# A change to a kernel

A Trainium2 kernel in raw Bass. Each change is traced through the code before it is run; then its result is given, and at the end why.

## The inputs

From the reference program:

~~~python
kernel_name = 'mk_seq_preln_d2_jaxref_r8_ba61b9'
~~~

The reference program's inputs, by name, type and shape:

~~~text
L0_attn_x: float32 [4, 1024, 128]
L0_attn_wq: float32 [128, 128]
L0_attn_bq: float32 [128]
L0_attn_wk: float32 [128, 128]
L0_attn_bk: float32 [128]
L0_attn_wv: float32 [128, 128]
L0_attn_bv: float32 [128]
L0_attn_wo: float32 [128, 128]
L0_attn_bo: float32 [128]
L0_ffn_Wqkv: float32 [6, 128, 3072]
L0_ffn_q_scale: float32 [6, 64]
L0_ffn_k_scale: float32 [6, 64]
L0_ffn_Wo: float32 [6, 1024, 128]
L0_ffn_ln_g: float32 [6, 128]
L0_ffn_ln_b: float32 [6, 128]
L0_ffn_W1: float32 [6, 128, 682]
L0_ffn_b1: float32 [6, 682]
L0_ffn_W2: float32 [6, 341, 128]
L0_ffn_b2: float32 [6, 128]
L1_attn_W_Q: float32 [128, 128]
L1_attn_W_K: float32 [128, 128]
L1_attn_W_V: float32 [128, 128]
L1_attn_W_O: float32 [128, 128]
L1_ffn_g1: float32 [128]
L1_ffn_g2: float32 [128]
L1_ffn_Wq: float32 [128, 128]
L1_ffn_Wkc: float32 [32, 128]
L1_ffn_Wvc: float32 [32, 128]
L1_ffn_Wo: float32 [128, 128]
L1_ffn_Wr: float32 [8, 128]
L1_ffn_expert_bias: float32 [8]
L1_ffn_sW1: float32 [128, 128]
L1_ffn_sW2: float32 [128, 128]
L1_ffn_sW3: float32 [128, 128]
L1_ffn_eW1: float32 [8, 128, 128]
L1_ffn_eW2: float32 [8, 128, 128]
L1_ffn_eW3: float32 [8, 128, 128]
~~~

## The kernel

This version passes the check below. Parts that the changes do not touch are left out, as marked.

~~~python
from collections import defaultdict
from contextlib import ExitStack
from itertools import cycle
import numpy as np
import concourse.bass as bass
from concourse import mybir
F32 = mybir.dt.float32
F32R = mybir.dt.float32r
BF16 = mybir.dt.bfloat16
U32 = mybir.dt.uint32
I32 = mybir.dt.int32
ACT = mybir.ActivationFunctionType
ALU = mybir.AluOpType
AX = mybir.AxisListType
P = 128
D = 128
BATCH, SEQ = 4, 1024
TILES = SEQ // P
NT = BATCH * TILES
BANK = 512
CHUNKS = SEQ // BANK
TPB = BANK // P
HEADS_PER_UNIT = 4
ROWS = P // HEADS_PER_UNIT
EPS_LN, EPS_RMS = 1e-5, 1e-6
PAUSE1, PAUSE2, CLOSED, ENDING, PREPARE = 2, 4, 3, 16, 24
MASKED = -1.0e30
DEPTH, LHEADS, LDIM, WINDOW = 6, 16, 64, 32
# ... lines 29 to 34 stand in the diff
ROUNDS, LAGS = 12, (0, 14, 23, 29)
FED_EVERY, OPENING_EVERY, PREPARING_EVERY = (3, 0), (4, 2), (6, 4)
FBLOCKS = [(k, min(P, FF - k)) for k in range(0, FF, P)]
DHEADS, DDIM = 4, 32
EXPERTS = 8
# ... lines 40 to 43 left out
    def wait_ge(self, semaphore, value):
        if value > self.passed.get(semaphore.name, 0):
            self.passed[semaphore.name] = value
            self.engine.wait_ge(semaphore, value)
class Tally:
    def __init__(self, semaphore):
        self.semaphore, self.count = semaphore, 0
    def step(self):
        self.count += 1
        return self.semaphore, 1
    def now(self):
        return self.semaphore, self.count
# ... lines 56 to 62 left out
        self.banks = [psum[:, n, :] for n in range(8)]
        self.filled = [self.semaphore(f"bank{n}_filled") for n in range(8)]
        self.emptied = [self.semaphore(f"bank{n}_emptied") for n in range(8)]
        self.fills = [0] * 8
        self.chain = Tally(self.semaphore("vector_chain"))
# ... lines 68 to 74 left out
        self.mean_var = self.sb(scope, "mean_var", [2, TILES, 2])
        self.spread = self.sb(scope, "spread", [2, TILES, 2])
# ... lines 77 to 84 left out
    def sb(self, scope, name, shape, dt=F32):
        return scope.enter_context(self.nc.sbuf_tensor(name, [P] + list(shape), dt))
    def place(self, order, rings):
        number, slot, counts = {}, {}, {}
        for step in order:
# ... lines 90 to 105 left out
        loaded, ones_set, turned = (self.semaphore(n) for n in ("dma_constants", "ones_set", "constants_cast"))
# ... lines 107 to 123 left out
        e, q, chain, mo = self.nc.vector, self.vector, self.chain, self.moments[:, slot]
# ... lines 125 to 127 left out
    def norm_root(self, slot, rms=False):
        e, q, chain = self.nc.vector, self.vector, self.chain
# ... lines 130 to 142 left out
    def norm_apply(self, slot, src, dst, done, rms=False):
        e, q, chain = self.nc.vector, self.vector, self.chain
# ... lines 145 to 153 left out
    def inverse_root(self, dst, src, tmp, done=None):
        e, q, chain = self.nc.vector, self.vector, self.chain
# ... lines 156 to 177 left out
def bcast(ap, axis, n):
    shape = list(ap.shape)
    return ap.unsqueeze(axis).to_broadcast(shape[:axis] + [n] + shape[axis:])
def by_tile(bank):
    return bank.rearrange("p (t d) -> p t d", t=TPB)
GAP, LATE, PROBS, SIDE = 6, 3, 12, -1
# ... lines 184 to 187 left out
    at = {}
    def put(slot, *step):
        at.setdefault(slot, []).append(step)
# ... lines 191 to 226 left out
    for slot in sorted(at):
        order.extend(sorted(at[slot], key=lambda step: rank.get(step[0], 4)))
    return order
def mha_stage(chip, name, w_names, biases, rot, causal, local=None):
    nc, ins, x, ident, banks = chip.nc, chip.ins, chip.x, chip.ident, chip.banks
    filled, emptied = chip.filled, chip.emptied
    dim, scale = 8, float(1.0 / np.sqrt(np.float32(8)))
# ... lines 234 to 236 left out
    number, slot = chip.place(order, dict(
        first=cycle((0, 1, 2)), **{kind: singles for kind in ("second", "weights", "turn_x", "project", "turn_k", "turn_q1",
                                                           "turn_q2", "turn_back", "turn_o", "conclude")}))
# ... lines 240 to 245 left out
    sem = chip.semaphores(name, "dma_weights dma_bias cleared top_cleared normed rotated biased zeroed k_split q_split "
                                "v_copied rounded shifted valued finished dma_blocks blocks_cast")
    with ExitStack() as scope:
        sb = lambda label, shape, dt=F32: chip.sb(scope, f"{name}_{label}", shape, dt)
# ... lines 250 to 254 left out
        prob = [sb(f"prob{n}", [BANK]) for n in range(PROBS)]
        top2 = [sb(f"top2_{n}", [TILES, CHUNKS, HEADS_PER_UNIT]) for n in range(2)]
        top = sb("top", [TILES, HEADS_PER_UNIT])
        ot, o, rsum = sb("ot", [SEQ]), sb("o", [TILES, D]), sb("rsum", [TPB, HEADS_PER_UNIT])
        w_qkv, w_out, raw = sb("w_qkv", [3 * D]), sb("w_out", [D]), sb("raw", [4, D])
        bias = sb("bias", [4 * D]) if biases else None
# ... lines 261 to 296 left out
                at, projected = slot["project", 0, tiles.stop - 1]
# ... lines 298 to 367 left out
                        q.wait_ge(sem["shifted"], i + 1)
# ... lines 369 to 515 left out
        def vector_():
# ... lines 517 to 534 left out
            for step in order:
# ... lines 536 to 561 left out
                    q.wait_ge(sem["shifted"], i - 1)
# ... lines 563 to 565 left out
                if kind == "shift":
# ... lines 567 to 572 left out
                    e.tensor_reduce(top[:, :, :], top2[i % 2][:, :, :, :].rearrange("p t c g -> p t g c"), AX.X, ALU.max,
                                    negate=True).then_inc(*chain.step())
# ... lines 575 to 579 left out
                    e.tensor_tensor(low, top[:, :, :], high.bitcast(F32), ALU.subtract).then_inc(sem["shifted"], 1)
# ... lines 581 to 610 left out
        def gpsimd_():
# ... lines 612 to 618 left out
            e.memset(qx[1][:, :, :, 3 * dim:ROWS].bitcast(F32), 0.0).then_inc(sem["cleared"], 1)
# ... lines 620 to 631 left out
            for step in order:
# ... lines 633 to 641 left out
                        q.wait_ge(sem["cleared"], 1)
# ... lines 643 to 646 left out
                if kind == "rotate":
# ... lines 648 to 652 left out
                    else:
                        q.wait_ge(sem["rounded"], 1)
                        e.tensor_tensor(kx[:, :, :, dim:2 * dim], heads(turn1, D, 2 * D), kx[:, :, :, 0:dim].bitcast(F32),
                                        ALU.subtract).then_inc(sem["k_split"], 1)
# ... lines 657 to 663 left out
                    if i:
                        q.wait_ge(sem["cleared"], 1)
                        e.memset(qx[i % 2][:, :, :, 3 * dim:3 * dim + 2].bitcast(F32), 0.0).then_inc(sem["zeroed"], 1)
                    if biases:
                        q.wait_ge(sem["normed"], i + 1)
                        e.tensor_tensor(rows(i), rows(i), bcast(bias[:, 3 * D:4 * D], 1, TILES),
                                        ALU.add).then_inc(sem["biased"], 1)
# ... lines 671 to 674 left out
        gpsimd_()
# ... lines 676 to 696 stand in the diff
    number = {place: i for i, place in enumerate(stream)}
    def put(period, time, *step):
        events.append((PERIOD * period + time, len(events), step))
# ... lines 700 to 704 left out
    for k, (moved, placed, turned) in enumerate((((-8, 1), (-8, 1.1), (-8, 2)), ((-4, 1), (1, PLACE_X), (2, 16.0)))):
# ... lines 706 to 710 left out
            put(*turned, "rest", "turn_x", 0, k, c)
# ... lines 712 to 718 stand in the diff
        begin = 4 * TILES * l
        if l:
            put(begin - 4 * TILES + FF_BEGINS + 4, 0, "load", l)
        for c, time in enumerate(PIECES["project"]):
            put(begin - 1 if l else -8, time + 1.2, "part_qk", l, c)
            put(begin - 1 if l else -8, time + 1.9, "rest_qk", l, c)
# ... lines 725 to 730 left out
        for n, part in enumerate(parts):
# ... lines 732 to 756 left out
        for n, step in enumerate(fills):
# ... lines 758 to 768 left out
        self.chip, self.sem = chip, chip.semaphores("b", "dma_small dma_qk dma_vo dma_kept entered")
# ... lines 770 to 772 left out
        self.turned = both[:, 3 * SEQ:5 * SEQ].rearrange("p (t d) -> p t d", t=TILES)
# ... lines 774 to 776 left out
        self.w_raw, self.w_v, w_o, base, scale, self.gain, self.lift, b1 = (
            both[:, int(end) - size:int(end)] for end, size in zip(ends, sizes))
        self.w_o = w_o.rearrange("p (c d) -> p c d", c=PAIRS)
        self.base_table = base.rearrange("p (t k d) -> p t k d", t=TILES, k=4)
        self.qk_scale = scale.rearrange("p (n l d) -> p n l d", n=2, l=DEPTH)
# ... lines 782 to 792 left out
        with self.chip.nc.allow_non_contiguous_dma(reason="parameters by feature, a few thousand words"):
# ... lines 794 to 803 left out
        chip, x = self.chip, self.chip.x
        e, q, chain = chip.nc.vector, chip.vector, chip.chain
# ... lines 806 to 813 left out
def local_stage(chip, local):
    nc, ins, x, y, ident, banks = chip.nc, chip.ins, chip.x, chip.y, chip.ident, chip.banks
    filled, emptied = chip.filled, chip.emptied
    window_mask, opening_mask = (chip.masks[:, 2 * P + 2 * WINDOW * k:2 * P + 2 * WINDOW * (k + 1)] for k in range(2))
    order, stream, tile = local_order()
    single = dict(turn_x=6, turn_f=6, up=6, down=6, out=7)
    paired = dict(project=0, turn=2, turn_w=2, fold=2)
    slot, ending = {}, cycle((6, 0, 1))
    for step in order:
        kind = step[0]
        if kind in ("turn_f", "up", "down") and step[1:3] == (DEPTH - 1, BATCH - 1):
# ... lines 825 to 835 left out
        elif kind in paired or kind in single and (kind != "out" or step[2] == 0):
# ... lines 837 to 839 left out
    nth, steps_of = {}, defaultdict(list)
    for step in order:
        steps_of[step[0]].append(step)
        nth[step] = len(steps_of[step[0]])
    all_of = lambda kind, i: max(nth.get((kind, i, c), 0) for c in range(4))
    earlier = lambda step, back: steps_of[step[0]][nth[step] - 1 - back][1:] if nth[step] > back else None
    number_of = lambda l, b: BATCH * l + b
    half_of = lambda l, b, h: CHUNKS * (BATCH * l + b) + h
    early = [("turn_x", 0, b, c) for b in range(2) for c in range(CHUNKS)]
# ... lines 849 to 861 stand in the diff
        w2 = [sb(f"w2_{n}", [len(FBLOCKS), D]) for n in range(2)]
        w_v, w_o = local.w_v, local.w_o
        w_vt = w_v[:, :].rearrange("p (a b) -> p a b", a=PAIRS)
        w_vo = [sb(f"w_vo{n}", [2 * PAIRS, D]) for n in range(2)]
        table = sb("table", [TILES, 4, LDIM])
        flat = x[:, :, :].rearrange("p t d -> p (t d)")
        part_of_x = [flat[:, BANK * n:BANK * (n + 1)] for n in range(8)]
        rot, prob = part_of_x[0:ROTS], [part.rearrange("p (s h k) -> p s h k", s=2, h=HPC) for part in part_of_x[ROTS:8]]
        square = [sb(f"square{n}", [BANK])[:, :] for n in range(2)]
        cross = [sb(f"cross{n}", [BANK])[:, :] for n in range(3)]
        norm = [sb(f"norm{n}", [2, 2 * LHEADS]) for n in range(2)]
        bounded = [sb(f"bounded{n}", [2 * LHEADS, 2]) for n in range(2)]
        xs_x, prev = ([sb(f"{label}{n}", [TILES, D]) for n in range(2)] for label in ("xs_x", "prev"))
        xs_f = sb("xs_f", [TILES, D])
        shifted = {what: sb(f"shifted_{what}", [TILES, D // 2]) for what in "xf"}
# ... lines 877 to 879 left out
        products = ((0, 0), (0, 1), (1, 0))
# ... lines 881 to 887 stand in the diff
        batch = lambda b: slice(TILES * b, TILES * (b + 1))
        half_batch = lambda b, h: slice(TILES * b + TPB * h, TILES * b + TPB * (h + 1))
        xst_of = lambda l, b: xst[(BATCH * l + b) % 2]
        xs_of = lambda what, k: xs_x[k % 2] if what == "x" else xs_f
        def sync_():
# ... lines 893 to 895 left out
            for step in order:
                kind = step[0]
                if kind == "load" and step[1]:
                    l = step[1]
                    q.wait_ge(sem["parted_up"], l)
# ... lines 901 to 908 left out
                    q.wait_ge(sem["parted_qk"], 4 * (l + 1))
# ... lines 910 to 920 left out
                if kind == "move":
                    l, b, what = step[1:4]
                    if what == "f":
# ... lines 924 to 927 left out
                        tiles, heads_of = slice(lo, lo + TPB), slice(lo + 1, min(lo + TPB + 1, TILES))
                    else:
                        u, tiles, heads_of = number_of(l, b), slice(0, TILES), slice(1, TILES)
# ... lines 931 to 935 left out
                    half, to = kept_y[:, 1, batch(b), :], shifted[what]
                    q.wait_ge(sem["cleared"], 4)
                    q.wait_ge(sem[f"placed_{what}"], u)
                    for lo, hi in ((0, SHIFT_CUT), (SHIFT_CUT, P - 1)):
                        e.dma_start(to[lo + 1:hi + 1, tiles, :], half[lo:hi, tiles, :]).then_inc(sem[f"dma_{what}"], 16)
                    e.dma_start(to[0:1, heads_of, :], half[P - 1:P, heads_of.start - 1:heads_of.stop - 1, :]).then_inc(
                        sem[f"dma_{what}"], 16)
                if kind == "behind":
                    k = number_of(*step[1:])
                    before, now = prev[k % 2], xs_x[k % 2]
                    q.wait_ge(sem["placed_x"], k + 1)
                    e.dma_start(before[WINDOW:P, :, :], now[0:P - WINDOW, :, :]).then_inc(sem["dma_prev"], 16)
                    e.dma_start(before[0:WINDOW, 1:TILES, :], now[P - WINDOW:P, 0:TILES - 1, :]).then_inc(sem["dma_prev"], 16)
            for c in range(4):
# ... lines 950 to 955 stand in the diff
            started = set()
            for step in order:
                kind, i = step[0], step[1] if len(step) > 1 else None
                n, use = slot.get(step, (None, None))
                if kind == "project":
                    l, b, t = stream[i]
# ... lines 962 to 964 left out
                    q.wait_ge(sem["parted_qk"], 4 * l + c + 1)
# ... lines 966 to 969 left out
                    made.then_inc(filled[n], 1)
# ... lines 971 to 977 stand in the diff
                    made.then_inc(filled[n], 1)
                if kind == "score":
                    l, b, t = stream[i]
# ... lines 981 to 985 left out
                    for odd in range(2 if step[2] == 0 else 0):
                        n, use = slot["score", i, odd]
                        half = slice(LDIM * odd, LDIM * (odd + 1))
# ... lines 989 to 995 left out
                    for p in range(4 * step[2], 4 * step[2] + 4):
                        for w in range(WPT):
# ... lines 998 to 1005 left out
                            for lo, to in spans:
                                for odd in range(2):
                                    half = slice(LDIM * odd, LDIM * (odd + 1))
# ... lines 1009 to 1022 left out
                    q.wait_ge(sem["blocked"], all_of("block", i))
# ... lines 1024 to 1077 left out
                if kind == "up":
                    l, b, c, part, f = step[1:]
                    lo, size = FBLOCKS[f]
                    q.wait_ge(sem["parted_f"], half_of(l, b, c) + 1)
                    q.wait_ge(sem["parted_up"], l + 1)
# ... lines 1083 to 1087 left out
                if kind == "down":
# ... lines 1089 to 1094 left out
                        made = e.matmul(banks[n][:, 0:D], hidden[0:size, f, P * t:P * (t + 1)],
                                        w2[l % 2][0:size, f, :], start=f == 0, stop=f == len(FBLOCKS) - 1)
# ... lines 1097 to 1102 stand in the diff
                kind, i = step[0], step[1] if len(step) > 1 else None
                n, use = slot.get(step, (None, None))
                full = kind == "empty" or kind == "turn_x" and step in early
                if kind == "empty":
                    kind, step = step[1], step[1:]
                    i, (n, use) = step[1], slot.get(step, (None, None))
                if kind == "square":
                    r, before = nth[step] - 1, earlier(step, 2)
                    n, use = slot["project", i, step[2]]
                    q.wait_ge(filled[n], use)
# ... lines 1113 to 1122 stand in the diff
                    pairs = slice(4 * (c % 2), 4 * (c % 2) + 4)
                    by_pair = banks[n].rearrange("p (a q) -> p a q", a=4)
                    q.wait_ge(filled[n], use)
                    if i > 1:
                        for odd in range(2):
                            at, scored = slot["score", i - 2, odd]
# ... lines 1129 to 1131 left out
                if kind == "part_qk":
# ... lines 1133 to 1136 left out
                        at, projected = slot["project", tile[l - 1, BATCH - 1, TILES - 1], c]
                        q.wait_ge(filled[at], projected)
                    e.copy(w_qk[0][:, columns], w_raw[:, columns]).then_inc(sem["high_qk"], 1)
                if kind == "part_up":
# ... lines 1141 to 1144 left out
                        q.wait_ge(filled[at], ended)
# ... lines 1146 to 1155 stand in the diff
                    q.wait_ge(filled[n], use)
                    if i:
                        at, summed = slot["out", i - 1, 0]
                        q.wait_ge(filled[at], summed)
                    e.copy(mixed[:, :, WINDOW * w:WINDOW * (w + 1)],
                           banks[n].rearrange("p (h q) -> p h q", h=2 * PAIRS)).then_inc(emptied[n], 1)
                if kind == "turn_x" and full:
# ... lines 1163 to 1168 left out
                    e.copy(xst[k % 2][0][:, BANK * c:BANK * (c + 1)], banks[n]).then_inc(sem["high_x"], 1)
                if kind == "turn_f" and full:
# ... lines 1171 to 1173 left out
                    q.wait_ge(sem["parted_f"], u)
                    e.activation(xnt[:, :], banks[n], ACT.Identity, bias=lift[:, l:l + 1],
                                 scale=gain[:, l:l + 1]).then_inc(emptied[n], 1)
# ... lines 1177 to 1180 left out
                    e.copy(xnt_parts[0][:, :], xnt[:, :]).then_inc(sem["high_f"], 1)
                if kind == "up" and full and step[4]:
# ... lines 1183 to 1186 left out
                    if k:
                        before = ("down", (k - 1) // (CHUNKS * BATCH), (k - 1) // CHUNKS % BATCH, (k - 1) % CHUNKS, TPB - 1)
                        at, ended = slot[before]
# ... lines 1190 to 1201 stand in the diff
                    q.wait_ge(sem["rooted"], half_of(l, b, t // TPB) + 1)
                    e.activation(xs_f[:, t, :], xs_f[:, t, :], ACT.Identity, bias=chip.spread[:, k % 2, t, 0:1],
                                 scale=chip.spread[:, k % 2, t, 1:2]).then_inc(sem["normed"], 1)
                if kind == "gelu":
                    l, b, c = step[1:]
# ... lines 1207 to 1212 stand in the diff
                at, u, tiles = k % 2, CHUNKS * k + h, slice(TPB * h, TPB * (h + 1))
                mo, mv, sd = chip.moments[:, at], chip.mean_var[:, at], chip.spread[:, at]
                root, mean, var, tmp = sd[:, tiles, 1], mv[:, tiles, 0], mv[:, tiles, 1], sd[:, tiles, 0]
# ... lines 1216 to 1218 left out
                elif part < 2 * TPB:
                    q.wait_ge(sem["norm_parts"], last * u + part - TPB + 1)
                    made = e.bn_aggr(mv[:, TPB * h + part - TPB, :], mo[:, TPB * h + part - TPB, :])
                else:
# ... lines 1223 to 1230 stand in the diff
            for step in order:
                kind, i = step[0], step[1] if len(step) > 1 else None
                n, use = slot.get(step, (None, None))
                if kind == "enter":
                    local.enter(i)
                if kind == "empty":
# ... lines 1237 to 1241 left out
                if kind == ("rest", "turn_x"):
                    l, b, c = step[1:]
                    high, low = (part[:, BANK * c:BANK * (c + 1)] for part in xst_of(l, b))
                    q.wait_ge(sem["high_x"], nth[step])
                    e.tensor_tensor(low, banks[n], high.bitcast(F32), ALU.subtract).then_inc(emptied[n], 1)
                if kind == ("rest", "turn_f"):
                    q.wait_ge(sem["high_f"], half_of(*step[1:]) + 1)
                    e.tensor_tensor(xnt_parts[1][:, :], xnt[:, :], xnt_parts[0][:, :].bitcast(F32),
                                    ALU.subtract).then_inc(sem["parted_f"], 1)
# ... lines 1251 to 1253 left out
                    q.wait_ge(sem["high_qk"], 4 * l + c + 1)
                    e.tensor_tensor(w_qk[1][:, columns], w_raw[:, columns], w_qk[0][:, columns].bitcast(F32),
                                    ALU.subtract).then_inc(sem["parted_qk"], 1)
                if kind == "rest_up":
                    q.wait_ge(sem["high_up"], step[1] + 1)
                    e.tensor_tensor(w1[1][:, :], up_raw, w1[0][:, :].bitcast(F32), ALU.subtract).then_inc(sem["parted_up"], 1)
                if kind == "rope":
# ... lines 1261 to 1265 left out
                    q.wait_ge(sem["squared"], nth["square", i, c])
# ... lines 1267 to 1269 left out
                    q.wait_ge(sem["table"], TILES * l + t + 1)
                    e.tensor_tensor(by_head(rot[r % ROTS]), by_head(banks[n]), bcast(table[:, t, k, :], 1, HPC),
                                    ALU.mult).then_inc(*chain.step())
                    if before:
                        q.wait_ge(sem["roped"], nth["add", *before])
                    e.tensor_tensor(by_head(cross[(nth[step] - 1) % 3]), by_head(banks[n]), bcast(table[:, t, k + 1, :], 1, HPC),
                                    ALU.mult).then_inc(emptied[n], 1)
                if kind == "sum_squares":
                    c = step[2]
# ... lines 1279 to 1295 stand in the diff
                    n, use = slot["score", i, c]
                    q.wait_ge(filled[n], use)
# ... lines 1298 to 1323 stand in the diff
                    if i:
                        for w in range(WPT):
                            at, gathered = slot["gather", i - 1, w]
                            q.wait_ge(filled[at], gathered)
                    e.transpose(prob_t[:, :, HPC * c:HPC * (c + 1), :], prob[c][:, :, :, :]).then_inc(sem["blocked"], 1)
                if kind == "join":
# ... lines 1330 to 1336 left out
                    e.tensor_tensor(rows, rows, by_half(banks[n][:, 0:D]), ALU.add).then_inc(emptied[n], 1)
                if kind in ("turn_w", "fold"):
# ... lines 1339 to 1343 left out
                    else:
                        l, odd, c = step[1:]
                        if l > 1:
                            at, ended = slot["out", tile[l - 2, BATCH - 1, TILES - 1], 0]
# ... lines 1348 to 1354 stand in the diff
                        q.wait_ge(sem["normed"], TPB * (half_of(l, b, h) - 2))
                    norm_part(number_of(l, b), h, part)
                if kind == ("emptied", "up") and not step[4]:
# ... lines 1358 to 1361 left out
                    e.scalar_tensor_tensor(out=hidden[0:size, f, :], in0=banks[n][0:size, :],
                                           scalar=b1[0:size, part, f, l:l + 1], in1=hidden[0:size, f, :],
                                           op0=ALU.add, op1=ALU.mult).then_inc(emptied[n], 1)
                if kind == ("emptied", "down"):
# ... lines 1366 to 1369 left out
                    e.tensor_tensor(rows, rows, by_half(banks[n][:, 0:D]), ALU.add).then_inc(emptied[n], 1)
        def gpsimd_():
            e, q, chain = nc.gpsimd, chip.gpsimd, chip.pool_chain
            for what in "xf":
                e.memset(shifted[what][0:1, 0, :], 0.0).then_inc(sem["cleared"], 1)
            for n in range(2):
# ... lines 1376 to 1383 stand in the diff
                    l, t = step[1:]
# ... lines 1385 to 1394 stand in the diff
                    k, done = number_of(l, b), sem[f"placed_{what}"]
                    rows, tiles, u = xs_of(what, k), slice(0, TILES), k
                    if what == "f":
                        h = step[4]
                        tiles, u = slice(TPB * h, TPB * (h + 1)), half_of(l, b, h)
# ... lines 1400 to 1402 left out
                    elif k > 1:
# ... lines 1404 to 1406 left out
                    e.tensor_copy(rows[:, tiles, 0:D // 2], kept_y[:, 0, batch(b), :][:, tiles, :]).then_inc(*chain.step())
                    q.wait_ge(*chain.now())
# ... lines 1409 to 1422 stand in the diff
                    q.wait_ge(sem["inverted"], INVERT_PARTS * (i + 1))
                    q.wait_ge(sem["roped"], nth["add", i, c])
                    e.tensor_tensor(rh, rh, bcast(norm[i % 2][:, 1, HPC * c:HPC * (c + 1)], 2, LDIM),
                                    ALU.mult).then_inc(sem["scaled"], 1)
                if kind == "weigh":
                    c = step[2]
# ... lines 1429 to 1435 stand in the diff
                    rows = kept_y[:, :, half_batch(b, h), :]
# ... lines 1437 to 1439 left out
                    e.tensor_tensor(rows, rows, bcast(by_half(b2[:, l, :]), 2, TPB), ALU.add).then_inc(sem["biased"], 1)
# ... lines 1441 to 1444 left out
        def give_back(b):
            chip.gpsimd.wait_ge(chip.x_dma[b], 32)
            rows = x[:, batch(b), :].rearrange("p t (h d) -> p h t d", h=2)
            nc.gpsimd.tensor_tensor(rows, rows, kept_y[:, :, batch(b), :], ALU.add).then_inc(sem["returned"], 1)
# ... lines 1449 to 1458 left out
SCORES, BEHIND, LAG, POWERS, ADDED = DHEADS * TILES, 8, 3, 12, 8
def shared_order():
    at = {}
    def put(slot, *step):
        at.setdefault(slot, []).append(step)
# ... lines 1464 to 1501 left out
    for slot in sorted(at):
        order.extend(sorted(at[slot], key=lambda step: rank.get(step[0], 5)))
    return order
def moe_stage(chip):
    nc, ins = chip.nc, chip.ins
    with ExitStack() as scope:
        sb = lambda label, shape, dt=F32: chip.sb(scope, f"d_{label}", shape, dt)
        n_w = EXPERTS + 1
        raw, turned = [sb(f"raw{k}", [n_w, D]) for k in range(3)], [sb(f"turned{k}", [n_w, D]) for k in range(3)]
        router_raw, router, bias = sb("router_raw", [D]), sb("router", [EXPERTS]), sb("bias", [EXPERTS])
# ... lines 1512 to 1523 left out
def shared_attention(chip, experts_raw, experts, router_raw, router, experts_loaded):
    nc, ins, x, y, ident, banks = chip.nc, chip.ins, chip.x, chip.y, chip.ident, chip.banks
    filled, emptied = chip.filled, chip.emptied
    scale, width = float(1.0 / np.sqrt(np.float32(DDIM))), D + 2 * DDIM
    order = shared_order()
    side = cycle((3, 4, 5))
    number, slot = chip.place(order, dict(
        first=cycle((0, 1, 2)), **{kind: side for kind in ("second", "weights", "router", "expert", "turn_x", "project",
# ... lines 1532 to 1536 left out
    sem = chip.semaphores("d", "dma_weights cleared normed normed_rms k_split q_split v_copied shifted valued added "
                               "summed taken copied finished")
    with ExitStack() as scope:
        sb = lambda label, shape, dt=F32: chip.sb(scope, f"d_{label}", shape, dt)
# ... lines 1541 to 1544 left out
        prob = [sb(f"prob{n}", [BANK]) for n in range(POWERS)]
# ... lines 1546 to 1847 left out
def moe_experts(chip, turned, router, bias, gains, numbers):
# ... lines 1849 to 1857 left out
    with ExitStack() as scope:
# ... lines 1859 to 2020 left out
        def gpsimd_():
            e, q = nc.gpsimd, chip.gpsimd
            for step in order:
# ... lines 2024 to 2034 left out
                elif c == CHUNKS - 1:
                    before, summed = slot["down", b, expert, 0]
# ... lines 2037 to 2044 left out
def rotary_constants():
# ... lines 2046 to 2052 left out
    cos_c, sin_c = np.cos(ang), np.sin(ang)
    sign = np.array([-1] * 4 + [1] * 4, f)
    small = np.concatenate([cos_a, sin_a * sign, cos_c, sin_c * sign], -1)
    half = np.arange(0, LDIM, 2, dtype=f)
    freqs = t[:, None] * (f(1.0) / f(10000.0) ** (half / f(LDIM)))[None, :]
    base = (half + f(0.4 * LDIM)) / f(1.4 * LDIM)
# ... lines 2059 to 2066 stand in the diff
def mask_constants():
    i = np.arange(P)
    causal_qk = np.where(i[:, None] < i[None, :], MASKED, 0.0)
    q, k = np.arange(WINDOW)[:, None], np.arange(2 * WINDOW)[None, :] - WINDOW
    window = np.where((q < k) | (q > k + WINDOW), MASKED, 0.0)
    first = np.where(k < 0, MASKED, window)
# ... lines 2073 to 2076 left out
def block_constants():
    masks = mask_constants()
    blocks = [masks[:, P * n:P * (n + 1)].reshape(4, ROWS, P).transpose(1, 0, 2) for n in range(3)]
    return np.ascontiguousarray(np.tile(np.concatenate(blocks, 1).reshape(ROWS, -1), (4, 1)))
def constants():
    small, local = rotary_constants()
    return dict(c_small=small, c_local=local, c_masks=mask_constants(), c_blocks=block_constants())
def build(nc, ins, out, stages="ABCD"):
    with ExitStack() as scope:
        chip = Chip(nc, ins, scope)
        chip.constants()
        with ExitStack() as first_stages:
            local = LocalParts(chip, first_stages)
# ... lines 2090 to 2115 left out
~~~

## The check

Each version is built for the chip and then run in the instruction-level simulator with its race detector on. The run must end, and the outputs must be finite and agree with the reference within bounds. A version can fail by a data race, a semaphore race, a deadlock, NaN or inf, wrong values, a read of memory that it has not written, or a refusal by the build. The simulator fills memory that was never written with NaN and refuses most reads of bytes that still belong to an earlier tile.

## Change 1, to the kernel above

~~~diff
--- before.py
+++ after.py
@@ -29,6 +29,7 @@
 INNER = LHEADS * LDIM
 FF = int(D * 4 * 2 / 3)
 QK_SCALE = 8.0
+SQUARES_UP, LEAST_SQUARES = 2.0 ** 16, 1e-24
 WPT = P // WINDOW
 HPC = BANK // LDIM
 PAIRS = LHEADS // 2
@@ -676,21 +677,21 @@
         chip.meet()
 PERIOD = 15.8
 FF_BEGINS, FF_SLOTS, NORM_PARTS, LAST_PROJECT = 8, 3, 2 * TPB + 4, 3
-NORM_BEGINS, NORM_STEP, APPLY_BEGINS, APPLY_STEP, BIAS_BEGINS = 2.0, 0.55, 2.0, 0.6, 6.0
-MOVE_X, PLACE_X, MOVE_F, PLACE_F, SHIFT_CUT = 5.0, 12.0, 7.0, 16.5, 112
+NORM_BEGINS, NORM_STEP, APPLY_BEGINS, APPLY_STEP, BIAS_BEGINS = 14.363, 0.327, 2.993, 0.039, 74.433
+MOVE_X, PLACE_X, MOVE_F, PLACE_F, SHIFT_CUT = 21.319, 60.536, 46.833, 71.461, 112
 ROTS = 6
 PIECES = dict(
-    project=(0.29, 2.26, 8.62, 12.22), square=(3.47, 8.24, 10.89, 13.29), rope=(4.23, 10.44, 11.24, 15.80),
-    sum_squares=(9.15, 11.10, 12.42, 15.72), add=(12.15, 16.43, 18.41, 19.63), invert=(14.25, 15.94, 16.10),
-    scale=(18.56, 19.37, 19.62, 27.79), turn=(18.81, 20.62, 23.32, 29.42), copy_turned=(20.83, 23.54, 26.19, 30.02),
-    score=(30.62, 32.29), top=(34.55, 34.71), less=(35.28, 35.71), exp=(35.59, 36.09),
-    sum=(36.29, 36.51), invert_sum=(36.39, 37.10), weigh=(36.53, 37.46), block=(37.59, 39.49),
-    gather=(43.67,), spread=(42.51, 42.52, 43.74, 47.20), out=(49.64, 51.29, 52.13, 52.87), join=(54.63,))
+    project=(-4.745, 3.534, 8.828, 9.338), square=(-2.725, 0.680, 9.274, 10.280), rope=(-0.301, 1.863, 5.206, 10.002),
+    sum_squares=(3.197, 5.060, 9.448, 9.950), add=(52.266, 55.662, 58.085, 63.946), invert=(11.777, 15.159, 15.759),
+    scale=(65.584, 67.007), turn=(20.056, 25.054, 25.290, 27.117), copy_turned=(19.862, 21.833, 25.355, 29.442),
+    score=(30.694, 35.854), top=(31.885, 32.638), less=(32.487, 32.851), exp=(33.405, 33.920),
+    sum=(34.012, 34.464), invert_sum=(34.316, 34.684), weigh=(85.449, 86.717), block=(34.846, 36.000),
+    gather=(41.245,), spread=(42.745, 42.959, 43.674, 45.692), out=(53.565, 53.661, 53.729, 55.863), join=(50.639,))
 EARLY = 2
 INVERT_PARTS = len(PIECES["invert"])
 NORM_ROOT = 2 * TPB + 1
-REST = 0.7
-FF_PIECES = dict(fill=(15.99, 20.10, 24.25), empty=(17.52, 21.35, 24.51))
+REST = 0.206
+FF_PIECES = dict(fill=(18.355, 22.030, 24.345), empty=(15.755, 18.111, 20.398))
 def local_order():
     events = []
     stream = [(l, b, t) for l in range(DEPTH) for b in range(BATCH) for t in range(TILES)]
@@ -712,7 +713,7 @@
     for i, (l, b, t) in enumerate(stream):
         for kind, times in PIECES.items():
             for c, time in enumerate(times):
-                put(i, time, kind, i, c)
+                put(i, time, kind, i, 2 + c if kind == "scale" else c)
         if b == BATCH - 1 and l + 1 < DEPTH:
             put(i, max(PIECES["add"]) + 0.5, "table", l + 1, t)
     for l in range(DEPTH):
@@ -849,13 +850,13 @@
     last_up = lambda l, b, c: ("up", l, b, c, 0, len(FBLOCKS) - 1)
     last_ff = lambda l, b: ("down", l, b, CHUNKS - 1, TPB - 1)
     sem = dict(local.sem, **chip.semaphores("b", "dma_b2 dma_up dma_ff0 dma_ff1 dma_x dma_f dma_prev placed_x placed_f "
-                               "high_qk parted_qk high_up parted_up high_x high_f parted_f table squared summed roped inverted scaled powered weighed topped totalled norm_parts "
+                               "high_qk parted_qk high_up parted_up high_x high_f parted_f table squared summed roped inverted scaled lessened weighed topped totalled norm_parts "
                                "blocked biased rooted normed gelu cleared sums returned"))
     kept, kept_y = local.kept, local.kept_y
     with ExitStack() as scope:
         sb = lambda label, shape, dt=F32: chip.sb(scope, f"b_{label}", shape, dt)
         gain, lift, b1, qk_scale, base_table = local.gain, local.lift, local.b1, local.qk_scale, local.base_table
-        b2 = sb("b2", [DEPTH, D])
+        b2, less_scale = sb("b2", [DEPTH, D]), sb("less_scale", [2, DEPTH, LDIM // 2])
         w_raw, up_raw = local.w_raw, local.w_raw[:, 0:2 * FF]
         w_qk = [sb(f"w_qk_{part}", [2 * INNER], F32R) for part in ("high", "low")]
         w1 = [sb(f"w1_{part}", [2 * FF], F32R) for part in ("high", "low")]
@@ -881,7 +882,7 @@
         q_t = [sb(f"q_t{n}", [PAIRS, P]) for n in range(2)]
         k_t, mixed = sb("k_t", [PAIRS, 3, P]), sb("mixed", [2 * PAIRS, P])
         prob_t = sb("prob_t", [2, 2 * PAIRS, WINDOW])
-        stat = [sb(f"stat{n}", [3, HPC]) for n in range(4)]
+        stat = [sb(f"stat{n}", [2, HPC]) for n in range(4)]
         hidden = sb("hidden", [len(FBLOCKS), BANK])
         by_head = lambda a: a.rearrange("p (h d) -> p h d", h=HPC)
         per_head = lambda a: bcast(bcast(a, 1, 2), 3, WINDOW)
@@ -950,6 +951,8 @@
                 at, turned = slot["turn", len(stream) - 1, c]
                 q.wait_ge(filled[at], turned)
             for b in range(BATCH):
+                if b == BATCH - 1:
+                    q.wait_ge(sem["blocked"], all_of("block", len(stream) - 1))
                 e.dma_start(x[:, batch(b), :], kept[:, batch(b), :]).then_inc(chip.x_dma[b], 16)
         def tensor_():
             e, q = nc.tensor, chip.tensor
@@ -971,7 +974,10 @@
                 if kind == "turn":
                     c = step[2]
                     r = rot[(4 * i + c) % ROTS]
-                    q.wait_ge(sem["scaled"], nth["scale", i, c])
+                    if c < 2:
+                        q.wait_ge(sem["roped"], nth["add", i, c])
+                    else:
+                        q.wait_ge(sem["scaled"], nth["scale", i, c])
                     q.wait_ge(emptied[n], use - 1)
                     for p in range(4):
                         made = e.transpose(banks[n][:, P * p:P * (p + 1)], r[:, P * p:P * (p + 1)], ident[:, :])
@@ -1097,6 +1103,7 @@
                     made.then_inc(filled[n], 1)
         def scalar_():
             e, q = nc.scalar, chip.scalar
+            e.preload_act_table_set("natural_log_exp_and_others")
             q.wait_ge(sem["dma_small"], 176)
             q.wait_ge(sem["cleared"], 7)
             for step in order:
@@ -1113,10 +1120,16 @@
                     if before:
                         q.wait_ge(sem["summed"], nth["sum_squares", *before])
                     e.activation(square[r % 2], banks[n], ACT.Square).then_inc(sem["squared"], 1)
-                if kind == "invert" and step[2] == 0:
-                    q.wait_ge(sem["summed"], all_of("sum_squares", i))
-                    q.wait_ge(sem["inverted"], INVERT_PARTS * i)
-                    e.activation(bounded[i % 2][:, :, 0], norm[i % 2][:, 0, :], ACT.Sqrt).then_inc(sem["inverted"], 1)
+                if kind == "invert" and step[2] > 0:
+                    nm = norm[i % 2]
+                    q.wait_ge(sem["inverted"], INVERT_PARTS * i + step[2])
+                    if step[2] == 1:
+                        made = e.activation(nm[:, 1, :], nm[:, 0, :], ACT.Ln, scale=SQUARES_UP)
+                    else:
+                        if i > 1:
+                            q.wait_ge(sem["lessened"], 2 * (i - 1))
+                        made = e.activation(nm[:, 1, :], nm[:, 1, :], ACT.Exp, scale=-0.5)
+                    made.then_inc(sem["inverted"], 1)
                 if kind == "copy_turned":
                     c = step[2]
                     n, use = slot["turn", i, c]
@@ -1146,10 +1159,16 @@
                     e.copy(w1[0][:, :], up_raw).then_inc(sem["high_up"], 1)
                 if kind == "exp":
                     c = step[2]
-                    pr = prob[c]
-                    at, shifted = slot["score", i, c]
-                    q.wait_ge(emptied[at], shifted)
-                    e.activation(pr[:, :, :, :], pr[:, :, :, :], ACT.Exp).then_inc(sem["powered"], 1)
+                    j = 2 * i + c
+                    n, use = slot["score", i, c]
+                    scores = banks[n].rearrange("p (s h k) -> p s h k", s=2, h=HPC)
+                    q.wait_ge(sem["lessened"], nth["less", i, c])
+                    if i:
+                        q.wait_ge(sem["blocked"], nth["block", i - 1, c])
+                    for h in range(HPC):
+                        made = e.activation(prob[c][:, :, h, :], scores[:, :, h, :], ACT.Exp, bias=stat[j % 4][:, 0, h:h + 1],
+                                            scale=norm[i % 2][:, 1, 2 * h + c:2 * h + c + 1])
+                    made.then_inc(emptied[n], 1)
                 if kind == "spread":
                     w = step[2]
                     n, use = slot["gather", i, w]
@@ -1190,12 +1209,16 @@
                         q.wait_ge(filled[at], ended)
                     e.activation(hidden[0:size, f, :], banks[n][0:size, :], ACT.Identity,
                                  bias=b1[0:size, part, f, l:l + 1]).then_inc(emptied[n], 1)
-                if kind == "norm" and step[4] == NORM_ROOT:
+                if kind == "norm" and step[4] in (NORM_ROOT, NORM_ROOT + 1):
                     l, b, h, part = step[1:]
                     slot_of, tiles = number_of(l, b) % 2, slice(TPB * h, TPB * (h + 1))
                     q.wait_ge(sem["norm_parts"], (NORM_PARTS - 1) * half_of(l, b, h) + part)
-                    e.activation(chip.spread[:, slot_of, tiles, 0], chip.mean_var[:, slot_of, tiles, 1],
-                                 ACT.Sqrt).then_inc(sem["norm_parts"], 1)
+                    if part == NORM_ROOT:
+                        made = e.activation(chip.spread[:, slot_of, tiles, 0], chip.mean_var[:, slot_of, tiles, 1], ACT.Ln)
+                    else:
+                        made = e.activation(chip.spread[:, slot_of, tiles, 1], chip.spread[:, slot_of, tiles, 0], ACT.Exp,
+                                            scale=-0.5)
+                    made.then_inc(sem["norm_parts"], 1)
                 if kind == "apply":
                     l, b, t = step[1:]
                     k = number_of(l, b)
@@ -1207,6 +1230,7 @@
                     at, moved = slot["up", l, b, c, 1, len(FBLOCKS) - 1]
                     q.wait_ge(emptied[at], moved)
                     e.activation(hidden[:], hidden[:], ACT.Gelu).then_inc(sem["gelu"], 1)
+                    e.preload_act_table_set("natural_log_exp_and_others")
         def vector_():
             e, q, chain = nc.vector, chip.vector, chip.chain
             def norm_part(k, h, part):
@@ -1223,8 +1247,6 @@
                     q.wait_ge(sem["norm_parts"], last * u + part)
                     if part == 2 * TPB:
                         made = e.scalar_tensor_tensor(out=var, in0=var, scalar=EPS_LN, in1=var, op0=ALU.add, op1=ALU.max)
-                    elif part == NORM_ROOT + 1:
-                        made = e.reciprocal(root, tmp)
                     else:
                         made = e.scalar_tensor_tensor(out=tmp, in0=mean, scalar=-1.0, in1=root, op0=ALU.mult, op1=ALU.mult)
                 made.then_inc(sem["rooted" if part == last else "norm_parts"], 1)
@@ -1279,17 +1301,15 @@
                     r = nth["square", i, c] - 1
                     q.wait_ge(sem["squared"], r + 1)
                     if i > 1:
+                        q.wait_ge(sem["inverted"], INVERT_PARTS * (i - 2) + 1)
+                    e.tensor_reduce(bounded[i % 2][:, HPC * c:HPC * (c + 1), 0], by_head(square[r % 2]), AX.X,
+                                    ALU.add).then_inc(sem["summed"], 1)
+                if kind == "invert" and step[2] == 0:
+                    q.wait_ge(sem["summed"], all_of("sum_squares", i))
+                    q.wait_ge(sem["inverted"], INVERT_PARTS * i)
+                    if i > 1:
                         q.wait_ge(sem["scaled"], all_of("scale", i - 2))
-                    e.tensor_reduce(norm[i % 2][:, 0, HPC * c:HPC * (c + 1)], by_head(square[r % 2]), AX.X,
-                                    ALU.add).then_inc(sem["summed"], 1)
-                if kind == "invert" and step[2] > 0:
-                    nm = norm[i % 2]
-                    q.wait_ge(sem["inverted"], INVERT_PARTS * i + step[2])
-                    if step[2] == 1:
-                        made = e.tensor_reduce(nm[:, 0, :], bounded[i % 2][:, :, :], AX.X, ALU.max)
-                    else:
-                        made = e.reciprocal(nm[:, 1, :], nm[:, 0, :])
-                    made.then_inc(sem["inverted"], 1)
+                    e.tensor_reduce(norm[i % 2][:, 0, :], bounded[i % 2][:, :, :], AX.X, ALU.max).then_inc(sem["inverted"], 1)
                 if kind == "top":
                     c = step[2]
                     j = 2 * i + c
@@ -1298,26 +1318,25 @@
                     if i > 1:
                         q.wait_ge(sem["weighed"], nth["weigh", i - 2, c])
                     e.tensor_reduce(stat[j % 4][:, 0, :], banks[n].rearrange("p (s h k) -> p h s k", s=2, h=HPC), AX.XY,
-                                    ALU.max).then_inc(sem["topped"], 1)
+                                    ALU.max, negate=True).then_inc(sem["topped"], 1)
                 if kind == "less":
+                    c = step[2]
+                    j = 2 * i + c
+                    q.wait_ge(sem["topped"], nth["top", i, c])
+                    q.wait_ge(sem["inverted"], INVERT_PARTS * (i + 1))
+                    e.tensor_tensor(stat[j % 4][:, 0, :], stat[j % 4][:, 0, :], norm[i % 2][:, 1, c:LHEADS:2],
+                                    ALU.mult).then_inc(sem["lessened"], 1)
+                if kind == "sum":
                     c = step[2]
                     j = 2 * i + c
                     n, use = slot["score", i, c]
-                    q.wait_ge(sem["topped"], nth["top", i, c])
-                    if i:
-                        q.wait_ge(sem["blocked"], nth["block", i - 1, c])
-                    e.tensor_tensor(prob[c][:, :, :, :], banks[n].rearrange("p (s h k) -> p s h k", s=2, h=HPC),
-                                    per_head(stat[j % 4][:, 0, :]), ALU.subtract).then_inc(emptied[n], 1)
-                if kind == "sum":
-                    c = step[2]
-                    j = 2 * i + c
-                    q.wait_ge(sem["powered"], nth["exp", i, c])
+                    q.wait_ge(emptied[n], use)
                     e.tensor_reduce(stat[j % 4][:, 1, :], prob[c][:, :, :, :].rearrange("p s h k -> p h s k"), AX.XY,
                                     ALU.add).then_inc(sem["totalled"], 1)
                 if kind == "invert_sum":
                     j = 2 * i + step[2]
                     q.wait_ge(sem["totalled"], nth["sum", i, step[2]])
-                    e.reciprocal(stat[j % 4][:, 2, :], stat[j % 4][:, 1, :]).then_inc(sem["sums"], 1)
+                    e.reciprocal(stat[j % 4][:, 1, :], stat[j % 4][:, 1, :]).then_inc(sem["sums"], 1)
                 if kind == "block":
                     c = step[2]
                     q.wait_ge(sem["weighed"], nth["weigh", i, c])
@@ -1348,7 +1367,7 @@
                             q.wait_ge(filled[at], ended)
                         e.tensor_copy(w_vo[l % 2][:, HPC * odd + 4 * c:HPC * odd + 4 * (c + 1), :],
                                       banks[n].rearrange("p (a d) -> p a d", a=4)).then_inc(emptied[n], 1)
-                if kind == "norm" and step[4] != NORM_ROOT:
+                if kind == "norm" and step[4] not in (NORM_ROOT, NORM_ROOT + 1):
                     l, b, h, part = step[1:]
                     if part == 0:
                         q.wait_ge(sem["placed_f"], half_of(l, b, h) + 1)
@@ -1376,8 +1395,11 @@
                 e.memset(prev[n][0:WINDOW, 0, :], 0.0).then_inc(sem["cleared"], 1)
             e.memset(hidden[:], 0.0).then_inc(sem["cleared"], 1)
             for n in range(2):
-                e.memset(bounded[n][:, :, 1], 1e-12).then_inc(sem["cleared"], 1)
+                e.memset(bounded[n][:, :, 1], LEAST_SQUARES).then_inc(sem["cleared"], 1)
             q.wait_ge(sem["dma_small"], 176)
+            e.tensor_scalar(less_scale[:, :, :, :], qk_scale[:, :, :, LDIM // 2:LDIM], -1.0, None,
+                            ALU.mult).then_inc(*chain.step())
+            q.wait_ge(*chain.now())
             for step in order:
                 kind, i = step[0], step[1] if len(step) > 1 else None
                 if kind == "table":
@@ -1385,10 +1407,14 @@
                     if l:
                         at, roped = slot["project", tile[l - 1, BATCH - 1, t], 3]
                         q.wait_ge(emptied[at], roped)
+                    first, second = slice(0, LDIM // 2), slice(LDIM // 2, LDIM)
                     for k in (0, 2):
-                        for half in (slice(0, LDIM // 2), slice(LDIM // 2, LDIM)):
-                            made = e.tensor_tensor(table[:, t, k:k + 2, half], base_table[:, t, k:k + 2, :],
-                                                   bcast(qk_scale[:, k // 2, l, half], 1, 2), ALU.mult)
+                        e.tensor_tensor(table[:, t, k:k + 2, first], base_table[:, t, k:k + 2, :],
+                                        bcast(qk_scale[:, k // 2, l, first], 1, 2), ALU.mult)
+                        e.tensor_tensor(table[:, t, k, second], base_table[:, t, k, :], qk_scale[:, k // 2, l, second],
+                                        ALU.mult)
+                        made = e.tensor_tensor(table[:, t, k + 1, second], base_table[:, t, k + 1, :],
+                                               less_scale[:, k // 2, l, :], ALU.mult)
                     made.then_inc(sem["table"], 1)
                 if kind == "place":
                     l, b, what = step[1:4]
@@ -1409,14 +1435,12 @@
                     e.tensor_copy(rows[:, tiles, D // 2:D], shifted[what][:, tiles, :]).then_inc(done, 1)
                 if kind == "add":
                     c = step[2]
-                    r, half = 4 * i + c, LDIM // 2
+                    r = 4 * i + c
                     at, crossed = slot["project", i, c]
-                    rh, xh = by_head(rot[r % ROTS]), by_head(cross[(nth["rope", i, c] - 1) % 3])
+                    halves = lambda a: a.rearrange("p (h s d) -> p h s d", h=HPC, s=2)
+                    turned, crossing = halves(rot[r % ROTS]), halves(cross[(nth["rope", i, c] - 1) % 3])
                     q.wait_ge(emptied[at], crossed)
-                    e.tensor_tensor(rh[:, :, 0:half], rh[:, :, 0:half], xh[:, :, half:LDIM],
-                                    ALU.subtract).then_inc(*chain.step())
-                    e.tensor_tensor(rh[:, :, half:LDIM], rh[:, :, half:LDIM], xh[:, :, 0:half],
-                                    ALU.add).then_inc(sem["roped"], 1)
+                    e.tensor_tensor(turned, turned, crossing[:, :, ::-1, :], ALU.add).then_inc(sem["roped"], 1)
                 if kind == "scale":
                     c = step[2]
                     rh = by_head(rot[(4 * i + c) % ROTS])
@@ -1429,7 +1453,7 @@
                     j = 2 * i + c
                     pr = prob[c]
                     q.wait_ge(sem["sums"], nth["invert_sum", i, c])
-                    e.tensor_tensor(pr[:, :, :, :], pr[:, :, :, :], per_head(stat[j % 4][:, 2, :]),
+                    e.tensor_tensor(pr[:, :, :, :], pr[:, :, :, :], per_head(stat[j % 4][:, 1, :]),
                                     ALU.mult).then_inc(sem["weighed"], 1)
                 if kind == "bias":
                     l, b, h = step[1:]
@@ -2059,8 +2083,9 @@
     power = (t - SEQ // 2) / f(WINDOW // 2)
     scale = base[None, :] ** power[:, None]
     cos, sin = np.cos(freqs), np.sin(freqs)
-    local = np.concatenate([cos * scale * f(QK_SCALE), sin * scale * f(QK_SCALE),
-                            cos / scale, sin / scale], -1)
+    root = f(SQUARES_UP ** 0.5)
+    local = np.concatenate([cos * scale * f(QK_SCALE) * root, sin * scale * f(QK_SCALE) * root,
+                            cos / scale * root, sin / scale * root], -1)
     by_tile = lambda a: np.ascontiguousarray(
         a.astype(f).reshape(TILES, P, -1).transpose(1, 0, 2).reshape(P, -1))
     return by_tile(small), by_tile(local)
~~~

### Trace

1. The hunks, in order.
- Constants: `SQUARES_UP` = 65536, `LEAST_SQUARES` = 1e-24.
- Times: every piece is retimed. `scale` has two pieces, which `put` numbers c = 2, 3.
- Semaphores: `powered` becomes `lessened`. Tiles: `less_scale` is new, and `stat` goes from 3 rows to 2.
- sync: a wait on `blocked` before the DMA of batch 3.
- tensor: `turn` with c < 2 waits `roped`.
- scalar: table preloads. It takes invert parts 1 and 2 (Ln, Exp), `exp` straight from the score bank, and LayerNorm parts 9 and 10.
- vector: squares go to `bounded`, invert part 0 is a max, `top` is negated, `less` is a small multiply, the reciprocal is in place.
- gpsimd: memset value, `less_scale`, the signed table, one-instruction `add`, `weigh` on row 1.
- Host: the tables are multiplied by 256.

2. Algebra of q and k. `ACT.Square` reads the project bank, before the table is applied. Ln with `scale=SQUARES_UP` and then Exp with -0.5 give r = 1/(256·|x|), and the table carries 256, so k after `scale` is normalised. q stays multiplied by 256, and r_q enters in `exp`. Softmax needs exp(r·s − r·max). `top` with `negate=True` gives −max, `less` multiplies by r, and the activation computes r·s + bias. r is positive, so the maximum is preserved. A masked score near -1e30 times an ordinary r stays finite and exponentiates to 0.

3. Do the head indices agree? Score bank c holds heads 2p+c. `less` takes `c:LHEADS:2`, 8 values; `exp` takes `2 * h + c`. For c=1, h=7 both give column 15. `scale` with c=2,3 reads `HPC * c`, columns 16 to 31, the k heads. They agree.

4. Rotation signs. Before: first −= cross second, second += cross first. Now `table[:, t, k + 1, second]` is multiplied by `less_scale` = −qk_scale, so cross second is already negative, and `crossing[:, :, ::-1, :]` swaps the halves under ADD. The results are the same. Shapes: [P,8,2,32] on both sides. The swapped operand has a negative middle step and three free dimensions; partitions still come from dim 0. Whether the slicer takes `::-1` is not shown.

5. `less_scale`: [P,2,6,32], 1536 bytes. It is written after `dma_small` 176 and followed by `q.wait_ge(*chain.now())` before any table step. `stat` gives back 128 bytes. The full total cannot be formed.

6. Invert counts, INVERT_PARTS = 3. For i=0: part 0 waits `inverted` 0 and leaves 1; Ln waits 1, leaves 2; Exp waits 2, leaves 3. For i=5: 15, 16, 17, ending at 18. `scale` and `less` wait 3(i+1). All meet.

7. Does vector read `bounded[:, :, 1]` before the gpsimd memset? The vector engine shows no `cleared` wait of its own there. `sum_squares` waits `squared`, and scalar raises it only after `q.wait_ge(sem["cleared"], 7)`. The memsets count 2 + 2 + 1 + 2 = 7, so the chain orders it.

8. Reuse of `bounded` and `norm`. `sum_squares` i waits 3(i−2)+1, the max of i−2. Part 0 waits `scaled` for i−2 through `all_of`, whose range(4) finds c=3. Ln overwrites `nm[:, 1, :]`, yet the `lessened` wait stands only before Exp: can `less` or `exp` of i−2 still be reading? `exp(i-2,1)` sits on the scalar queue at 15.8i+2.32, Ln i at 15.8i+15.16. That exp already waited `lessened` = 2(i−1). The exp reads are over too: vector's `sum(i-2,1)`, at 15.8i+2.86, waits the `emptied[n]` that they raise, and vector's part 0 of i, at 15.8i+11.78, raises the `inverted` count that Ln waits. No gap remains.

9. `exp` and its bank. `lessened` implies `topped`, which implies that vector saw `filled[n]`, so vector's PSUM read ends before scalar's begins. The eight activations write `prob[c][:, :, h, :]`, [P,2,32] each, and the last raises `emptied[n]` to `use`; `sum` waits exactly that. Tensor's refill waits the same count. `prob[c]` is guarded by `blocked` of i−1. For i=0, the old writer `less` had nothing further than `topped`, and scalar inherits that through `lessened`.

10. `stat`. `top` waits `weighed` of i−2; that follows `sums`, `totalled`, and `emptied` from exp, so the bias reads are over. The in-place reciprocal waits `totalled`. `weigh` reads row 1 after `sums`. Four tiles, j%4, repeat at i−2.

11. LayerNorm. NORM_ROOT = 9 and last = 11. Part 8 raises `norm_parts` to 11u+9, Ln waits 11u+9, Exp waits 11u+10, vector part 11 waits 11u+11. Exp writes `spread[...,1]`, which vector multiplies by −mean. Vector excludes 9 and 10, so neither runs twice.

12. Do the new times deadlock? Take gpsimd, shifted late. `weigh(i,0)` at 85.45 follows `add(i+2,0)` at 83.87, which needs `rope(i+2,0)`, vector 31.30. Vector's `block(i,0)` at 34.85 waits for that weigh and comes later than that rope. `weigh(i,1)` at 86.72 precedes `add(i+2,1)` at 87.26. `top(i,0)` at 31.89 needs the second half of the scores, tensor 35.854; before that stands `project(i+2,1)` at 35.13, which needs `rope(i+1,3)` at 25.80. `turn(i+1,0)` is 35.856, just after.

13. More order. `rope(i+2,0)` reuses rot of `turn(i,2)`, tensor 25.29, which needs `scale(i,2)`, gpsimd 65.58, behind `weigh(i-2,1)` at 55.1. `join(i)` at 50.64 needs `out` at 55.86; before it tensor has `project(i+3,1)` at 50.93, needing `rope(i+2,3)` at 41.60, and `turn(i+2,0)` at 51.66, needing `rope(i+2,0)`. No cycle appears. Feed-forward placement lines are partly left out.

14. Restoring x. `prob` is parts 6 and 7, columns 3072 to 4095, exactly batch 3. The added wait `all_of("block", last)` covers its last reader. `turn` with c<2 waits `roped`, the last writer of those rot parts.

15. Table set. The Trainium skill lists `natural_log_exp_and_others` with both exp and ln, and filler functions in every set; Gelu needs another, and the preload follows it. The builder's preload call is not shown.

16. Weighing. Values, counts and reuse all close. The riskiest new access is scalar's `exp` on the score bank and `norm`, closed by `q.wait_ge(sem["lessened"], nth["less", i, c])`. What remains is the unseen retimed feed-forward order and builder acceptance of `::-1`. The forecast is that it passes.

Verdict before the run: it passes the check (chance of passing: 76 in 100).

### Result

The version passed the check. It also gave the right result on a Trainium2 chip.

## Why change 1 passed

A near version deadlocked:

~~~text
DeadlockException: Deadlock detected!
simulate(): machine quiescent with 17 timeline(s) still parked — deadlock:
  Core 0: DVE waits for an instruction of its own.
  Core 0: DVE is stuck at I-54896 (TensorReduce, kernel.py:1312): b_summed (Sem169) is 3 and must be >= 4. DVE I-54898 (TensorReduce, kernel.py:1305) would add 1, but comes 1 instruction after this wait, on the same engine; 764
~~~

From that version to this one (the hunks that bear on the fault; 2 others are left out):

~~~diff
--- before.py
+++ after.py
@@ -678,19 +678,19 @@
 PERIOD = 15.8
 FF_BEGINS, FF_SLOTS, NORM_PARTS, LAST_PROJECT = 8, 3, 2 * TPB + 4, 3
-NORM_BEGINS, NORM_STEP, APPLY_BEGINS, APPLY_STEP, BIAS_BEGINS = 2.0, 0.55, 2.0, 0.6, 6.0
-MOVE_X, PLACE_X, MOVE_F, PLACE_F, SHIFT_CUT = 5.0, 12.0, 7.0, 16.5, 112
+NORM_BEGINS, NORM_STEP, APPLY_BEGINS, APPLY_STEP, BIAS_BEGINS = 14.363, 0.327, 2.993, 0.039, 74.433
+MOVE_X, PLACE_X, MOVE_F, PLACE_F, SHIFT_CUT = 21.319, 60.536, 46.833, 71.461, 112
 ROTS = 6
 PIECES = dict(
-    project=(0.29, 2.26, 8.62, 12.22), square=(3.47, 8.24, 10.89, 13.29), rope=(4.23, 10.44, 11.24, 15.80),
-    sum_squares=(9.15, 11.10, 12.42, 15.72), add=(12.15, 16.43, 18.41, 19.63), invert=(14.25, 15.94, 16.10),
-    scale=(19.62, 27.79), turn=(18.81, 20.62, 23.32, 29.42), copy_turned=(20.83, 23.54, 26.19, 30.02),
-    score=(30.62, 32.29), top=(34.55, 34.71), less=(35.28, 35.71), exp=(35.59, 36.09),
-    sum=(36.29, 36.51), invert_sum=(36.39, 37.10), weigh=(36.53, 37.46), block=(37.59, 39.49),
-    gather=(43.67,), spread=(42.51, 42.52, 43.74, 47.20), out=(49.64, 51.29, 52.13, 52.87), join=(54.63,))
+    project=(-4.745, 3.534, 8.828, 9.338), square=(-2.725, 0.680, 9.274, 10.280), rope=(-0.301, 1.863, 5.206, 10.002),
+    sum_squares=(3.197, 5.060, 9.448, 9.950), add=(52.266, 55.662, 58.085, 63.946), invert=(11.777, 15.159, 15.759),
+    scale=(65.584, 67.007), turn=(20.056, 25.054, 25.290, 27.117), copy_turned=(19.862, 21.833, 25.355, 29.442),
+    score=(30.694, 35.854), top=(31.885, 32.638), less=(32.487, 32.851), exp=(33.405, 33.920),
+    sum=(34.012, 34.464), invert_sum=(34.316, 34.684), weigh=(85.449, 86.717), block=(34.846, 36.000),
+    gather=(41.245,), spread=(42.745, 42.959, 43.674, 45.692), out=(53.565, 53.661, 53.729, 55.863), join=(50.639,))
 EARLY = 2
 INVERT_PARTS = len(PIECES["invert"])
 NORM_ROOT = 2 * TPB + 1
-REST = 0.7
-FF_PIECES = dict(fill=(15.99, 20.10, 24.25), empty=(17.52, 21.35, 24.51))
+REST = 0.206
+FF_PIECES = dict(fill=(18.355, 22.030, 24.345), empty=(15.755, 18.111, 20.398))
 def local_order():
     events = []
~~~

In this change part 0 of `invert` moves from scalar to vector, the engine that also runs `sum_squares`. It waits `q.wait_ge(sem["summed"], all_of("sum_squares", i))`, and vector itself makes those increments. The code decides the rule: events are sorted by time into each engine's program, so all four `sum_squares` must precede part 0. Here `sum_squares=(3.197, 5.060, 9.448, 9.950)` ends before `invert=(11.777, 15.159, 15.759)` begins, a margin of 1.827.

The near version kept `sum_squares=(9.15, 11.10, 12.42, 15.72)` and `invert=(14.25, 15.94, 16.10)`. For tile 0 three sums come before 14.25 and the fourth at 15.72, after the wait. The message says the same: I-54896 finds `b_summed` at 3, needs 4, and I-54898 on the same engine would add the missing 1 later. A wait that its own queue must satisfy afterwards never ends.

The kernel before the change had exactly those times and passed, because part 0 was scalar's `ACT.Sqrt`: scalar waited there while vector went on to the fourth sum. The retimed `PIECES` line is what keeps the move safe.

The trace in hindsight. The forecast was right. Steps 12 and 13 did the decisive kind of work, testing the new times against engine order, and their sums recount correctly. They took up `top`, `weigh`, `rope` and `join`, but never the pair that the near run shows: step 6 counts `inverted` only and step 8 takes up part 0's `all_of` wait only for `scaled`, not for `summed`, so 9.950 before 11.777 went unchecked. The result settles the builder's acceptance of `::-1` and of the table preload, and the unseen feed-forward order that steps 13 and 16 left open.

To carry over. When an instruction moves to the engine that produces what it waits for, compare its place in that engine's program with the last producer: times that were harmless across two engines can make the engine wait on itself.
